# A change to a kernel

A Trainium2 kernel in raw Bass. Each change is traced through the code before it is run; then its result is given, and at the end why.

## The inputs

The reference program's inputs, by name, type and shape:

~~~text
x: float32 [64, 32, 256]
ctx_1024: float32 [64, 257, 256]
L0_xattn_Wq: float32 [256, 256]
L0_xattn_bq: float32 [256]
L0_xattn_Aq: float32 [8, 256]
L0_xattn_Bq: float32 [256, 8]
L0_xattn_Wk: float32 [256, 256]
L0_xattn_bk: float32 [256]
L0_xattn_Ak: float32 [8, 256]
L0_xattn_Bk: float32 [256, 8]
L0_xattn_Wv: float32 [256, 256]
L0_xattn_bv: float32 [256]
L0_xattn_Av: float32 [8, 256]
L0_xattn_Bv: float32 [256, 8]
L0_xattn_Wo: float32 [256, 256]
L0_xattn_bo: float32 [256]
L0_xattn_Ao: float32 [8, 256]
L0_xattn_Bo: float32 [256, 8]
L0_attn_ln1_g: float32 [256]
L0_attn_ln1_b: float32 [256]
L0_attn_ln2_g: float32 [256]
L0_attn_ln2_b: float32 [256]
L0_attn_tm_mu_k: float32 [256]
L0_attn_tm_mu_v: float32 [256]
L0_attn_tm_mu_r: float32 [256]
L0_attn_time_decay: float32 [256]
L0_attn_time_first: float32 [256]
L0_attn_Wk: float32 [256, 256]
L0_attn_Wv: float32 [256, 256]
L0_attn_Wr: float32 [256, 256]
L0_attn_Wo: float32 [256, 256]
L0_attn_router_w: float32 [256, 8]
L0_attn_cm_mu_k: float32 [8, 256]
L0_attn_cm_mu_r: float32 [8, 256]
L0_attn_eWk: float32 [8, 256, 512]
L0_attn_eWv: float32 [8, 512, 256]
L0_attn_eWr: float32 [8, 256, 256]
L0_ffn_w1s: float32 [256, 1024]
L0_ffn_w2s: float32 [256, 1024]
L0_ffn_w3s: float32 [1024, 256]
L0_ffn_W1: float32 [8, 256, 1024]
L0_ffn_W2: float32 [8, 256, 1024]
L0_ffn_W3: float32 [8, 1024, 256]
L0_ffn_Wg: float32 [256, 8]
~~~

## The kernel

This version passes the check below. Parts that the changes do not touch are left out, as marked.

~~~python
from contextlib import ExitStack
import concourse.bass as bass
from concourse import mybir
P = 128
F32 = mybir.dt.float32
BF16 = mybir.dt.bfloat16
I32 = mybir.dt.int32
U32 = mybir.dt.uint32
ALU = mybir.AluOpType
ACT = mybir.ActivationFunctionType
AX = mybir.AxisListType.X
EPS = 1e-5
# ... lines 13 to 39 left out
def perceiver_block(nc, x_in, ctx_n, ctx_t, w_att, lora, early_in, late_in, w_mix,
                    w_moe, w1s, w2s, w3s, W1, W2, W3, Wg, out):
    BATCH, S, D = x_in.shape
    KD = D // P
    G = BATCH * S // P
    BG = P // S
    TC = 2
    TL = TC * P + 1
    KW = TL + S
# ... lines 49 to 54 left out
    TOK = BATCH * S
    SP1 = S + 1
    assert KD == 2 and BG == 4
# ... lines 58 to 60 left out
    with cx, nc.allow_non_contiguous_dma(reason="per-channel vectors, one element a partition"):
        def sb(name, shape, dt=F32, where=cx):
            return where.enter_context(nc.sbuf_tensor(name, shape, dt))
# ... lines 64 to 76 left out
        xz = sb("xz", [P, G, D])
        iota_e = sb("iota_e", [P, E])
        tile_lo = sb("tile_lo", [P, G])
        NT1 = (2 * TOK - E) // P + E
        iota_t = sb("iota_t", [P, NT1])
        iota_bf = sb("iota_bf", [P, P], BF16)
        tile_bf = sb("tile_bf", [P, NT1], BF16)
        chunk_id = sb("chunk_id", [P, G])
        part_id = sb("part_id", [P, 1])
        ws12 = a_x2[:].rearrange("p c d -> p (c d)").rearrange("p (i k h) -> p i k h", i=2, k=KD)
        r2_w = sb("r2_w", [P, KD, E])
        before_m = sb("before_m", [P, P], BF16)
        ones_m = sb("ones_m", [P, P], BF16)
        ones_e = sb("ones_e", [P, E])
        chunk_on = sb("chunk_on", [P, E, G])
        logits2 = sb("logits2", [P, G, E])
        picked = sem("picked")
        def wait_picked(pool, before, s):
            if isinstance(s.n, int):
                pool.wait_ge(picked, before + s.n + 1)
            else:
                pool.drain()
        slot1 = sb("slot1", [P, 2, G], U32)
        gate = sb("gate", [P, 2, G])
        t_w = sb("t_w", [P, 4, KD, D])
        ws3 = t_w[:].rearrange("p i k d -> p (i k d)").rearrange("p (f d) -> p f d", d=D)
        late = sb("late", [P, LATE])
        r_w = late[:, 0:16].rearrange("p (k e) -> p k e", e=E)
        mu = late[:, 16:22].rearrange("p (i k) -> p i k", k=KD)
        g1, b1, wd, u_c, g2_c, b2_c = (late[:, 22 + 2 * i:24 + 2 * i] for i in range(6))
        cm_mu = late[:, 34:34 + 2 * E * KD].rearrange("p (i e k) -> p i e k", i=2, k=KD)
        g2, b2 = (late[:, 66 + D * i:66 + D * (i + 1)] for i in range(2))
        wexp = sb("wexp", [P, KD])
        wneg = sb("wneg", [P, KD])
        e_room = sb("e_room", [P, KD])
        e_top = sb("e_top", [P, 1])
        r_low = sb("r_low", [P, 1])
        zero_rows = sb("zero_rows", [BATCH, D])
        w_tab = sb("w_tab", [P, KD, P])
        rs_2 = sb("rs_2", [P, G])
        st0, mv0, rs0 = (sb(n, [P, 2, w]) for n, w in (("st0", 6), ("mv0", 2), ("rs0", 3)))
        st1, mv1, rs1 = (sb(n, [P, 2, w]) for n, w in (("st1", 6), ("mv1", 2), ("rs1", 5)))
        smx, snm, srec = (sb(n, [P, 2, 1]) for n in ("smx", "snm", "srec"))
        ssum = sb("ssum", [P, 3, 1])
        st3, mv3, rs3 = (sb(n, [P, 2, w]) for n, w in (("st3", 6), ("mv3", 2), ("rs3", 3)))
        CAP_T = TOK // P
        T_ROWS = (E * CAP_T + E) * P
        logits = sb("logits", [P, G, E])
        top = sb("top", [P, G, 8])
        top_at = sb("top_at", [P, 2, 8], U32)
        hot = sb("hot", [P, G, 2, E])
        listed = sb("listed", [P, G, 2], U32)
        moved, moved_a = sb("moved", [P, E]), sb("moved_a", [P, E])
        moved_k, late_k, lim_k = (sb(n, [P, 2 * G]) for n in ("moved_k", "late_k", "lim_k"))
        mask = sb("mask", [P, 2, E], BF16)
# ... lines 132 to 139 stand in the diff
        taken_a, lim_a = sb("taken_a", [P, E + 1]), sb("lim_a", [P, E])
# ... lines 141 to 147 stand in the diff
        FLOATS_B = 10768
        arena_a = sb("arena_a", [P, FLOATS_A], F32, moe_scope)
        arena_b = sb("arena_b", [P, FLOATS_B], F32, moe_scope)
        class Carve:
            def __init__(self, arena, size, at=0):
                self.arena, self.size, self.at = arena, size, at
            def take(self, *shape):
                n = 1
                for d in shape:
                    n *= d
                lo, self.at = self.at, self.at + n
                assert self.at <= self.size, (self.at, self.size)
                flat = self.arena[:, lo:self.at]
                if len(shape) == 1:
                    return flat
                names = " ".join("abcd"[:len(shape)])
                return flat.rearrange(f"p ({names}) -> p {names}", **{"abcd"[i]: d for i, d in enumerate(shape)})
        N3 = 3
        in_a = Carve(arena_a, FLOATS_A)
        kT = [in_a.take(BG, KD, KW) for _ in range(N3)]
        ctx_sb = in_a.take(N3, BG * TC * D + D)
        KEY_F, VAL_F = BG * KD * KW, BG * TC * D + D
        assert in_a.at == N3 * (KEY_F + VAL_F) and N3 * KEY_F + VAL_F >= E * KD * FK
        early = in_a.take(EARLY)
        bq_c, bk_c = early[:, 0:KD], early[:, KD:2 * KD]
        bv_b, bo_b = early[:, 4:4 + D], early[:, 4 + D:4 + 2 * D]
        hn, v_own, o_nat = (in_a.take(2, D) for _ in range(3))
        hnT, qT, oT = (in_a.take(2, KD, P) for _ in range(3))
        prob = in_a.take(2, KW)
        probT = in_a.take(2, 3, P)
        w_T = in_a.take(4, KD, D)
        lora_sb = Carve(arena_b, FLOATS_B).take(8, D)[0:R]
        EI = 4
        in_b = Carve(arena_b, FLOATS_B)
        z_in = in_b.take(2, D)
        xn = [in_b.take(KD, BG, SP1) for _ in range(2)]
        pp, dk, e1b, e2b, e_in, evb, num, den, rw = (in_b.take(2, D) for _ in range(9))
        aa = in_b.take(2, D)
        z3, ei = in_b.take(2, D), in_b.take(EI, D)
        zT3 = in_b.take(2, KD, P)
        bb, er = in_b.take(D), in_b.take(2, D)
        rise, xm = in_b.take(KD, P), in_b.take(2, 3, KD, P)
        NM = 3
        in_a = Carve(arena_a, FLOATS_A)
        ewk_sb = in_a.take(E, KD * FK)
        ewv_sb = in_a.take(E, FKC * D)
        ewr_sb = xz[:].rearrange("p c d -> p (c d)").rearrange("p (e k) -> p e k", e=E)
        pair, y = in_a.take(NM, 2 * D), in_a.take(NM, D)
        wk_e = in_a.take(2, KD * FK)
        in_b = Carve(arena_b, FLOATS_B)
        prevT, diffT, xk, xr = (in_b.take(2, KD * P) for _ in range(4))
        assert in_b.at <= 4 * D + 2 * KD * BG * SP1 + 2 * D
        h_relu = sb("h_relu", [P, 2, FK], F32, moe_scope)
        hT = sb("hT", [P, 2, FK], F32, moe_scope)
        sig = sb("sig", [P, 2, D], F32, moe_scope)
        scratch = sb("scratch", [P, NT1 * E], F32, moe_scope)
# ... lines 204 to 212 stand in the diff
            return one_sems[-1]
        def sems1(names):
            return (sem1(n) for n in names.split())
        ld_w, ld_e, ld_lora, ld_y = sems1("ld_w ld_e ld_lora ld_y")
        X_PARTS = ((0, 1), (1, 4), (4, 8), (8, 12), (12, 16))
        ld_x = [sem1(f"ld_x{i}") for i in range(len(X_PARTS))]
        ld_kt = [sem1(f"ld_kt{i}") for i in range(N3)]
        ld_ctx = [sem1(f"ld_ctx{i}") for i in range(N3)]
        po_id, dv_set, pe_lora, wneg_done, po_mix = sems1("po_id dv_set pe_lora wneg_done po_mix")
        pe_h, pe_q, pe_v, pe_s, pe_pt, pe_o, pe_ot, pe_w = sems1("pe_h pe_q pe_v pe_s pe_pt pe_o pe_ot pe_w")
        dv_st0, dv_xm, dv_v, dv_max, dv_o, dv_x1, dv_st1 = sems1("dv_st0 dv_xm dv_v dv_max dv_o dv_x1 dv_st1")
        ac_hn, ac_a, ac_h, ac_q, ac_exp, ac_pt, ac_ot = sems1("ac_hn ac_a ac_h ac_q ac_exp ac_pt ac_ot")
        po_v0, po_p0, po_r0, po_v1, po_r1, po_m1, po_s1, po_t1, po_r2, po_xb = sems1("po_v0 po_p0 po_r0 po_v1 po_r1 po_m1 po_s1 po_t1 po_r2 po_xb")
        ld_moe_r, ld_moe_k, ld_moe_v = sems1("ld_moe_r ld_moe_k ld_moe_v")
        ei_out = [sem1(f"ei_out{i}") for i in range(EI)]
        zero_out, zero_tab_out = sems1("zero_out zero_tab_out")
        pe_z, pe_k, pe_vv, pe_r, pe_x, pe_e, pe_l, pe_rank, pe_tot = sems1(
            "pe_z pe_k pe_vv pe_r pe_x pe_e pe_l pe_rank pe_tot")
        ac_zin, ac_xn, ac_eb, ac_e, ac_er, ac_z3, ac_zT, ac_lg = sems1(
            "ac_zin ac_xn ac_eb ac_e ac_er ac_z3 ac_zT ac_lg")
        dv_dk, dv_aa, dv_ev, dv_den2, dv_rw, dv_x2, dv_mv, dv_mask, dv_prod, dv_slot, dv_map = sems1(
            "dv_dk dv_aa dv_ev dv_den2 dv_rw dv_x2 dv_mv dv_mask dv_prod dv_slot dv_map")
        po_set, po_num, po_v3, po_p3, po_r3, po_eg, po_ei, po_sum, po_tab = sems1(
            "po_set po_num po_v3 po_p3 po_r3 po_eg po_ei po_sum po_tab")
        m_pa, m_pr, m_ph, m_py, m_ap, m_asig, m_arelu, m_awk = sems1("m_pa m_pr m_ph m_py m_ap m_asig m_arelu m_awk")
        m_dd, m_dx, m_dsq, m_dy, m_mu, m_gap = sems1("m_dd m_dx m_dsq m_dy m_mu m_gap")
        m_pick = [sem1(f"m_pick{i}") for i in range(2 * NM + NT1 // NM)]
        m_got = [sem1(f"m_got{i}") for i in range(NM)]
        m_put = [sem1(f"m_put{i}") for i in range(NM)]
        m_x12, dv_map_a, dv_cnt_a, pe_tot_a, po_tab_a = sems1("m_x12 dv_map_a dv_cnt_a pe_tot_a po_tab_a")
        rt_consts = sem("rt_consts")
        ld_s = sem("ld_s")
# ... lines 245 to 251 stand in the diff
        TA = 9
        assert 2 * CUT - E + 1 >= TA
        MOE_AT = G + LAG
        MSTEPS = NT1 + 3
        def of_seq(t):
            return t.rearrange("p (j s) -> p j s", s=S)
        def upto(sem_of, eng, n):
            if n > 0:
                eng.wait_ge(sem_of, min(n, G))
        bMT, bMR, bMH, bMY = bS, bWV, bQR, bVV
        def picked_by(n):
            if n < NM:
                return m_pick[n], 16
            if TA <= n < TA + NM:
                return m_pick[NM + n - TA], 16
            return m_pick[2 * NM + n // NM], 16 * NM
        def mapped(eng, n):
            if n in (0, TA):
                eng.wait_ge(dv_map if n else dv_map_a, 1)
        def moe_pick(sp, tiles):
            for n in tiles:
                mapped(sp, n)
                if n == 0:
                    sp.wait_ge(po_tab_a, 2 * 16 * CUT)
                if n == TA:
                    sp.wait_ge(po_tab, 2 * 16 * (G - CUT))
                at = sp.value_load(place1[0:1, n:n + 1], min_val=0, max_val=T_ROWS // P - 1)
                sp.dma_start(pick[:, n], tab_e[bass.ds(at * P, P), :]).then_inc(picked_by(n)[0], 16)
        def moe_pool(pool):
            def gather(n):
                mapped(pool, n)
                if n in (0, TA):
                    for i in range(EI):
                        pool.wait_ge(ei_out[i], OUT_PER * len(range(i, G if n else CUT, EI)))
                if n == 0:
                    pool.wait_ge(zero_out, 16)
                    pool.wait_ge(dv_x1, G)
                e = pool.value_load(expert1[0:1, n:n + 1], min_val=0, max_val=E - 1)
# ... lines 290 to 299 stand in the diff
                                   allow_small_or_imprecise_dtypes=True).then_inc(rt_consts, 1)
                iota(iota_bf[:], [[1, P]], 0)
                iota(tile_bf[:], [[1, NT1]], 0)
                iota(chunk_id[:], [[1, G]], 0)
                iota(part_id[:], [[0, 1]], 1)
                nc.gpsimd.memset(chunk_on[:], 1.0)
                pool.drain()
                nc.gpsimd.memset(chunk_on[:, :, 0:1], 0.0).then_inc(rt_consts, 1)
            def step(m):
                n = m + NM
                if n < NT1:
                    gather(n)
                c = m - TA
                if 0 <= c < G:
                    if c == 0:
                        pool.wait_ge(dv_x2, G)
                        pool.wait_ge(ac_z3, G)
                    nc.gpsimd.tensor_tensor(x1[:, c], x1[:, c], a_x2[:, c], ALU.add).then_inc(m_x12, 1)
                if m == NT1 - NM:
                    routing_constants()
# ... lines 320 to 326 stand in the diff
                for q in range(2 * KD):
                    last = nc.tensor.transpose(bMT[:, q * P:(q + 1) * P], pair[:, n % NM, q * P:(q + 1) * P], ident[:])
                last.then_inc(m_pa, 1)
            def hidden(n):
                pe.wait_ge(m_dx, n + 1)
                pe.wait_ge(m_awk, n + 1)
                if n == 0:
                    pe.wait_ge(ac_er, G)
                need(pe, m_dsq, n)
                for f in range(FKC):
                    for k in range(KD):
                        last = nc.tensor.matmul(bMH[:, f * P:(f + 1) * P],
                                                wk_e[:, n % 2, k * FK + f * P:k * FK + (f + 1) * P],
                                                xk[:, n % 2, k * P:(k + 1) * P], start=k == 0, stop=k == KD - 1)
                last.then_inc(m_ph, 1)
            def receptance(n):
                mapped(pe, n)
                e = pe.value_load(expert1[0:1, n:n + 1], min_val=0, max_val=E - 1)
                if n == 0:
                    pe.wait_ge(dv_x1, G)
                    pe.wait_ge(dv_v, G)
                    pe.wait_ge(ld_moe_r, 16 * 3)
                need(pe, m_asig, n)
                for k in range(KD):
                    last = nc.tensor.matmul(bMR[:, 0:D], xr[:, n % 2, k * P:(k + 1) * P],
                                            ewr_sb[:, e, k * D:(k + 1) * D], start=k == 0, stop=k == KD - 1)
                last.then_inc(m_pr, 1)
            def down(n):
                e = pe.value_load(expert1[0:1, n:n + 1], min_val=0, max_val=E - 1)
                if n == 0:
                    pe.wait_ge(dv_ev, G)
                    pe.wait_ge(ld_moe_k, 16 * 4)
                    pe.wait_ge(ld_moe_v, 16 * 3)
                pe.wait_ge(m_dsq, n + 1)
                need(pe, m_dy, n)
                for f in range(FKC):
                    last = nc.tensor.matmul(bMY[:, 0:D], hT[:, n % 2, f * P:(f + 1) * P],
                                            ewv_sb[:, e, f * D:(f + 1) * D], start=f == 0, stop=f == FKC - 1)
                last.then_inc(m_py, 1)
            def step(m):
                if m < NT1:
                    turned(m)
                if 0 <= m - 1 < NT1:
                    hidden(m - 1)
                    receptance(m - 1)
                if 0 <= m - 2 < NT1:
                    down(m - 2)
            return step
        def moe_scalar(act):
            def copies(n):
                if n == 0:
                    act.wait_ge(pe_z, G)
                    act.wait_ge(pe_r, G)
                    act.wait_ge(dv_x1, G)
                    act.wait_ge(ld_moe_k, 16 * 4)
# ... lines 382 to 395 left out
            def store(n):
                act.wait_ge(m_dy, n + 1)
                act.dma_start(rows_y[n * P:(n + 1) * P, :], y[:, n % NM]).then_inc(m_put[n % NM], 16)
            def step(m):
                if m == 0:
                    nc.scalar.preload_act_table(ACT.Sigmoid)
                if m < NT1:
                    copies(m)
                if 0 <= m - 1 < NT1:
                    units(m - 1)
                if 0 <= m - 3 < NT1:
                    store(m - 3)
                if m == TA + 1:
# ... lines 409 to 412 left out
        def moe_vector(dve):
            def row_numbers():
# ... lines 415 to 425 left out
                nc.vector.tensor_scalar(lim_a[:], iota_e[:], float(TOK), None, ALU.mult)
                dve.drain()
                nc.vector.tensor_scalar(moved[:], moved[:], float(TA), None, ALU.add)
# ... lines 429 to 432 left out
                nc.vector.tensor_tensor(moved_a[:], moved_a[:], moved[:], ALU.subtract)
                dve.drain()
                spread(moved_k, moved[:])
                spread(late_k, moved_a[:])
                spread(lim_k, lim_a[:])
                at = listed[:].rearrange("p g k -> p (g k)")
                nc.vector.tensor_tensor(lim_k[:], lim_k[:], at, ALU.is_gt)
                dve.drain()
                nc.vector.tensor_tensor(late_k[:], late_k[:], lim_k[:], ALU.mult)
                dve.drain()
                nc.vector.tensor_tensor(moved_k[:], moved_k[:], late_k[:], ALU.add)
                dve.drain()
                nc.vector.scalar_tensor_tensor(slot1[:].rearrange("p k g -> p g k"),
                                               moved_k[:].rearrange("p (g k) -> p g k", k=2), float(P), listed[:],
                                               ALU.mult, ALU.add)
            def mixed(n):
                dve.wait_ge(m_ap, n + 1)
                nc.vector.tensor_tensor(diffT[:, n % 2], bMT[:, KD * P:], prevT[:, n % 2], ALU.subtract).then_inc(m_dd, 1)
                dve.drain()
                dve.wait_ge(m_mu, n + 1)
                need(dve, m_pr, n - 1)
                for i, o in enumerate((xk, xr)):
                    for k in range(KD):
                        h = slice(k * P, (k + 1) * P)
                        last = nc.vector.scalar_tensor_tensor(o[:, n % 2, h], diffT[:, n % 2, h],
                                                              mu_e[:, n % NM, i, k:k + 1], prevT[:, n % 2, h],
                                                              ALU.mult, ALU.add)
                last.then_inc(m_dx, 1)
            def squared(n):
                dve.wait_ge(m_arelu, n + 1)
                need(dve, m_py, n - 1)
                nc.vector.tensor_tensor(hT[:, n % 2], bMH[:], h_relu[:, n % 2], ALU.mult).then_inc(m_dsq, 1)
            def gated(n):
                dve.wait_ge(m_py, n + 1)
                dve.wait_ge(m_asig, n + 1)
                need(dve, m_put[n % NM], n // NM * 16)
                nc.vector.tensor_tensor(y[:, n % NM], bMY[:, 0:D], sig[:, n % 2], ALU.mult).then_inc(m_dy, 1)
            def step(m):
                if m < NT1:
                    mixed(m)
                if 0 <= m - 1 < NT1:
                    squared(m - 1)
                if 0 <= m - 2 < NT1:
                    gated(m - 2)
                if m == TA:
                    row_numbers()
            return step
        def mix_sync(sp):
            def load_x(i):
                lo, hi = X_PARTS[i]
                sp.dma_start(xz[:, lo:hi], x_nat[:, lo:hi]).then_inc(ld_x[i], 16)
            def load_keys(n):
                need(sp, pe_s, n - N3 + 1)
                sp.dma_start(kT[n % N3].rearrange("p j k t -> p (j k) t")[:, :, 0:TL],
# ... lines 487 to 496 stand in the diff
            load_x(1)
            load_keys(1)
            sp.dma_start(late[:], late_in).then_inc(ld_y, 16)
            sp.dma_start(t_w[:].rearrange("p i k o -> p (i k o)"), w_mix).then_inc(ld_y, 16)
            load_keys(2)
            load_x(2)
            for s in range(STEPS):
                n, g = s + N3, live(s - LAG - 4)
                if n in (5, 8):
                    load_x(3 if n == 5 else 4)
                if n < G:
# ... lines 508 to 514 stand in the diff
                if s == MOE_AT - 2:
                    moe_pick(sp, range(TA))
            sp.dma_start(r2_w[:], Wg.rearrange("(k p) e -> p k e", p=P)).then_inc(ld_s, 16)
            moe_pick(sp, range(TA, NT1))
            sp.wait_ge(m_x12, G)
            for i, w in enumerate((w1s, w2s)):
                sp.dma_start(ws12[:, i], w.rearrange("(k p) h -> p k h", p=P)).then_inc(ld_s, 16)
            sp.dma_start(ws3, w3s.rearrange("(f p) d -> p f d", p=P)).then_inc(ld_s, 16)
            for i in range(NM):
                sp.wait_ge(m_put[i], NT1 // NM * 16)
        def mix_pool(pool):
            nc.gpsimd.memset(ident[:], 0.0)
            nc.gpsimd.memset(eps_pow[:], -0.5)
            pool.drain()
            nc.gpsimd.affine_select(out=ident[:], in_=ident[:], compare_op=ALU.not_equal, fill=1.0,
                                    base=0, pattern=[[-1, P]], channel_multiplier=1).then_inc(po_id, 1)
            pool.wait_ge(ld_e, 16)
            def time_mix_constants():
                pool.wait_ge(ld_y, 16 * 2)
                nc.gpsimd.memset(zero_rows[:], 0.0)
                nc.gpsimd.memset(zero_tab[:], 0)
                nc.gpsimd.memset(w_tab[:], 0.0)
                pool.wait_ge(wneg_done, 1)
                nc.gpsimd.memset(e_top[:], E_TOP)
                nc.gpsimd.memset(r_low[:], R_LOW)
                nc.gpsimd.tensor_tensor(e_room[:], wexp[:], u_c, ALU.subtract)
                pool.drain()
                nc.gpsimd.tensor_scalar(e_room[:], e_room[:], E_TOP, None, ALU.add)
                for k in range(KD):
                    nc.gpsimd.tensor_scalar(w_tab[:, k], w_tab[:, k], wneg[:, k:k + 1], None, ALU.add)
                pool.drain()
                nc.gpsimd.memset(w_tab[:].rearrange("p k (j s) -> p (k j) s", s=S)[:, :, S - 1:S], NEG).then_inc(po_mix, 1)
            def routing_constants():
                nc.gpsimd.memset(ones_m[:], 1.0)
                nc.gpsimd.memset(before_m[:], 1.0)
                nc.gpsimd.memset(earlier[:, 0], 0.0)
                nc.gpsimd.memset(ones_e[:], 1.0)
                pool.drain()
                nc.gpsimd.affine_select(out=before_m[:], in_=before_m[:], compare_op=ALU.is_gt, fill=0.0, base=0,
                                        pattern=[[1, P]], channel_multiplier=-1)
                nc.gpsimd.iota(iota_e[:], [[1, E]], base=0, channel_multiplier=0, allow_small_or_imprecise_dtypes=True)
                nc.gpsimd.iota(tile_lo[:], [[P, G]], base=0, channel_multiplier=0, allow_small_or_imprecise_dtypes=True)
# ... lines 557 to 563 stand in the diff
                nc.gpsimd.memset(dk.rearrange("p r (q s) -> p (r q) s", s=S)[:, :, 0:1], -NEG)
                nc.gpsimd.memset(bb[:, 0:1], 0.0)
                nc.gpsimd.memset(aa[:, :, 0:1], 0.0).then_inc(po_set, 1)
            def rstd0(n):
                r = rs0[:, n % 2]
                pool.wait_ge(dv_st0, n + 1)
                need(pool, ac_hn, n - 1)
                nc.gpsimd.tensor_scalar(r[:, 0:1], mv0[:, n % 2, 1:2], EPS, None, ALU.add).then_inc(po_v0, 1)
                pool.wait_ge(po_v0, n + 1)
                nc.gpsimd.tensor_tensor(r[:, 1:2], r[:, 0:1], eps_pow[:], ALU.pow).then_inc(po_p0, 1)
                pool.wait_ge(po_p0, n + 1)
                nc.gpsimd.tensor_scalar(r[:, 2:3], mv0[:, n % 2, 0:1], -1.0, r[:, 1:2], ALU.mult, ALU.mult).then_inc(po_r0, 1)
            def rstd1(n):
                v, r = mv1[:, n % 2, 1:2], rs1[:, n % 2]
                pool.wait_ge(dv_st1, n + 1)
                need(pool, ac_a, n - 1)
                nc.gpsimd.tensor_scalar(r[:, 0:1], v, EPS, None, ALU.add).then_inc(po_v1, 1)
                pool.wait_ge(po_v1, n + 1)
                nc.gpsimd.tensor_tensor(r[:, 1:2], r[:, 0:1], eps_pow[:], ALU.pow).then_inc(po_r1, 1)
                pool.wait_ge(po_r1, n + 1)
                nc.gpsimd.tensor_scalar(r[:, 4:5], mv1[:, n % 2, 0:1], -1.0, r[:, 1:2], ALU.mult, ALU.mult).then_inc(po_m1, 1)
                nc.gpsimd.tensor_scalar(r[:, 2:3], v, r[:, 1:2], r[:, 1:2], ALU.mult, ALU.mult).then_inc(po_s1, 1)
                pool.wait_ge(po_s1, n + 1)
                nc.gpsimd.tensor_scalar(r[:, 3:4], r[:, 2:3], EPS, None, ALU.add).then_inc(po_t1, 1)
                pool.wait_ge(po_t1, n + 1)
                nc.gpsimd.tensor_tensor(rs_2[:, n:n + 1], r[:, 3:4], eps_pow[:], ALU.pow).then_inc(po_r2, 1)
            def with_bias(n):
                pool.wait_ge(ac_hn, n + 1)
                nc.gpsimd.tensor_tensor(xz[:, n], xz[:, n], bo_b, ALU.add).then_inc(po_xb, 1)
            def rstd3(n):
                r = rs3[:, n % 2]
                pool.wait_ge(dv_mv, n + 1)
                need(pool, ac_z3, n - 1)
                nc.gpsimd.tensor_scalar(r[:, 0:1], mv3[:, n % 2, 1:2], EPS, None, ALU.add).then_inc(po_v3, 1)
                pool.wait_ge(po_v3, n + 1)
                nc.gpsimd.tensor_tensor(r[:, 1:2], r[:, 0:1], eps_pow[:], ALU.pow).then_inc(po_p3, 1)
                pool.wait_ge(po_p3, n + 1)
                nc.gpsimd.tensor_scalar(r[:, 2:3], mv3[:, n % 2, 0:1], -1.0, r[:, 1:2], ALU.mult, ALU.mult).then_inc(po_r3, 1)
            def numerator(n):
                pool.wait_ge(dv_ev, n + 1)
                nc.gpsimd.tensor_tensor(num[:, n % 2], num[:, n % 2], aa[:, n % 2], ALU.add).then_inc(po_num, 1)
            def normed(n):
                pool.wait_ge(ac_z3, n + 1)
                need(pool, ei_out[n % EI], n // EI * OUT_PER)
                nc.gpsimd.tensor_tensor(ei[:, n % EI], z3[:, n % 2], g2, ALU.mult).then_inc(po_eg, 1)
                pool.wait_ge(po_eg, n + 1)
                nc.gpsimd.tensor_tensor(ei[:, n % EI], ei[:, n % EI], b2, ALU.add).then_inc(po_ei, 1)
            def count(n):
                pool.wait_ge(dv_mask, n + 1)
                need(pool, pe_rank, n)
                need(pool, po_sum, n)
                if n > CUT:
                    pool.wait_ge(pe_tot_a, 1)
                nc.gpsimd.tensor_tensor(earlier[:, (n + 1) % 2], earlier[:, n % 2], mask[:, n % 2], ALU.add).then_inc(po_sum, 1)
            def list_tokens(n):
                if n == 0:
                    pool.wait_ge(zero_tab_out, 16)
                pool.wait_ge(dv_slot, n + 1)
# ... lines 622 to 628 stand in the diff
                a, c = live(s), live(s - 2)
                w, g, h, i = (live(s - LAG - k) for k in (2, 4, 5, 6))
                if g is not None:
                    rstd3(g)
                if live(s + 1) is not None:
                    rstd0(s + 1)
                if w is not None:
                    numerator(w)
                if i is not None:
                    list_tokens(i)
                if g is not None:
                    normed(g)
                if h is not None:
                    count(h)
                if a is not None:
                    with_bias(a)
                if c is not None:
                    rstd1(c)
                if s == 1:
                    time_mix_constants()
                if s == 2:
                    routing_constants()
                if s == MOE_AT - 1:
                    for n in range(NM):
                        gather(n)
                if s >= MOE_AT:
                    moe(s - MOE_AT)
            for m in range(STEPS - MOE_AT, MSTEPS):
                moe(m)
        def mix_tensor(pe):
            pe.wait_ge(ld_lora, 16)
            for i in range(4):
                for ki in range(KD):
                    last = nc.tensor.matmul(lora_bank[i][:, ki * D:(ki + 1) * D], lora_sb[:, i, ki * P:(ki + 1) * P],
                                            lora_sb[:, 4 + i], start=True, stop=True)
                last.then_inc(pe_lora, 1)
            pe.wait_ge(po_id, 1)
            def hidden_T(n):
                pe.wait_ge(ac_hn, n + 1)
                if n == 0:
                    pe.wait_ge(dv_set, ZERO_SET + 1)
                need(pe, ac_h, n)
                need(pe, ac_ot, n - 2)
                need(pe, ac_xn, n - LAG)
                need(pe, ac_zT, n - LAG - 4)
                for k in range(KD):
                    last = nc.tensor.transpose(bT[:, k * P:(k + 1) * P], hn[:, n % 2, k * P:(k + 1) * P], ident[:])
                last.then_inc(pe_h, 1)
            def out_T(n):
                pe.wait_ge(dv_o, n + 1)
                upto(ac_h, pe, n + 3)
                need(pe, ac_ot, n)
                for k in range(KD):
                    last = nc.tensor.transpose(bT[:, k * P:(k + 1) * P], o_nat[:, n % 2, k * P:(k + 1) * P], ident[:])
                last.then_inc(pe_ot, 1)
# ... lines 684 to 721 left out
            def scores(n):
# ... lines 723 to 726 left out
                for k in range(KD):
                    for j in range(BG):
                        last = nc.tensor.matmul(bS[j * S:(j + 1) * S, 0:KW], qT[:, n % 2, k, j * S:(j + 1) * S],
                                                kT[n % N3][:, j, k], start=k == 0, stop=k == KD - 1)
                last.then_inc(pe_s, 1)
            def prob_T(n):
# ... lines 733 to 737 left out
                for j in range(BG):
                    last = nc.tensor.matmul(bPL[j * S:(j + 1) * S, TC * P + j * S:TC * P + (j + 1) * S],
                                            prob[:, n % 2, TL:KW], ident[:, j * S:(j + 1) * S], start=True, stop=True)
# ... lines 741 to 772 left out
            def attended(n):
# ... lines 774 to 779 left out
                for c in range(TC):
                    for j in range(BG):
                        last = nc.tensor.matmul(bXO[j * S:(j + 1) * S, 0:D], probT[:, n % 2, c, j * S:(j + 1) * S],
# ... lines 783 to 785 left out
            def keys(n):
# ... lines 787 to 790 left out
                if n >= CUT + 5:
                    pe.wait_ge(dv_cnt_a, 1)
                product(n, 0, bK).then_inc(pe_k, 1)
            def ranks(n):
# ... lines 795 to 798 left out
                if n == CUT:
# ... lines 800 to 850 left out
        def mix_scalar(act):
# ... lines 852 to 937 left out
            def scaled_in(n):
# ... lines 939 to 942 left out
                for k in range(KD):
                    last = nc.scalar.activation(xn[n % 2][:, k, :, 1:SP1], of_seq(bT[:, k * P:(k + 1) * P]),
# ... lines 945 to 1025 left out
        def mix_vector(dve):
# ... lines 1027 to 1041 left out
            def attended(n):
                dve.wait_ge(pe_o, n + 1)
                need(dve, pe_ot, n - 1)
                nc.vector.scalar_tensor_tensor(o_nat[:, n % 2], ctx_sb[:, n % N3, BG * TC * D:], prob[:, n % 2, TL - 1:TL],
# ... lines 1046 to 1058 left out
            def change(n):
# ... lines 1060 to 1062 left out
                now, prev = (xn[n % 2][:, :, :, o:o + S].rearrange("p k j s -> p (k j) s") for o in (1, 0))
                nc.vector.tensor_tensor(of_seq(rise.rearrange("p k t -> p (k t)")), now, prev, ALU.subtract)
            def mixed(n):
                need(dve, pe_r, n - 1)
                for i in range(3):
                    for k in range(KD):
                        last = nc.vector.scalar_tensor_tensor(of_seq(xm[:, n % 2, i, k]), of_seq(rise[:, k]), mu[:, i, k:k + 1],
                                                              xn[n % 2][:, k, :, 0:S], ALU.mult, ALU.add)
# ... lines 1071 to 1075 left out
            def key_rise(n):
                need(dve, ac_e, n - 1)
                nc.vector.tensor_tensor(of_seq(dk[:, n % 2])[:, :, 1:S], of_seq(bK[:, 0:D])[:, :, 1:S],
                                        of_seq(pp[:, n % 2])[:, :, 0:S - 1], ALU.subtract).then_inc(dv_dk, 1)
# ... lines 1080 to 1130 left out
            def slots(n):
                nc.vector.scalar_tensor_tensor(listed[:, n], top_at[:, n % 2, 0:2], float(TOK), rank[:],
                                               ALU.mult, ALU.add).then_inc(dv_slot, 1)
            def tile_map_a():
# ... lines 1135 to 1142 left out
                nc.vector.tensor_tensor(cmp_te[:, 0:TA], end_a[:].unsqueeze(1).to_broadcast([P, TA, E]),
                                        iota_t[:, 0:TA].unsqueeze(2).to_broadcast([P, TA, E]), ALU.is_le)
                nc.vector.tensor_tensor(start_a[:], end_a[:], full_a[:], ALU.subtract)
                dve.drain()
                nc.vector.reduce_sum(te_f[:, 0:TA], cmp_te[:, 0:TA], AX)
                nc.vector.tensor_scalar(lim_a[:], start_a[:], float(TA), None, ALU.min)
                dve.drain()
                nc.vector.tensor_scalar(expert1[:, 0:TA], te_f[:, 0:TA], float(E - 1), None, ALU.min)
                nc.vector.tensor_tensor(cmp_te[:, 0:TA], cmp_te[:, 0:TA],
                                        full_a[:].unsqueeze(1).to_broadcast([P, TA, E]), ALU.mult)
                nc.vector.scalar_tensor_tensor(te_f[:, 0:TA], te_f[:, 0:TA], float(CAP_T), iota_t[:, 0:TA],
                                               ALU.mult, ALU.add)
                dve.drain()
                nc.vector.reduce_sum(tb_f[:, 0:TA], cmp_te[:, 0:TA], AX)
                nc.vector.scalar_tensor_tensor(taken_a[:, 0:E], end_a[:], float(TA), lim_a[:], ALU.min, ALU.subtract)
                dve.drain()
                nc.vector.tensor_tensor(place1[:, 0:TA], te_f[:, 0:TA], tb_f[:, 0:TA], ALU.subtract).then_inc(dv_map_a, 1)
            def tile_map():
                left = NT1 - TA
# ... lines 1162 to 1177 left out
                nc.vector.tensor_scalar(expert1[:, TA:NT1], te_f[:, 0:left], float(E - 1), None, ALU.min)
# ... lines 1179 to 1185 left out
                nc.vector.scalar_tensor_tensor(place1[:, TA:NT1], te_f[:, 0:left], taken_a[:, 0:1], tb_f[:, 0:left],
# ... lines 1187 to 1198 left out
            for s in range(STEPS):
# ... lines 1200 to 1269 left out
                if h == CUT:
# ... lines 1271 to 1297 left out
        def routing(tag, choices, tiles, scores_in, softmax, table, tile_expert, slot_of, weights, pool_work=None, unit=None):
            with ExitStack() as rs:
# ... lines 1300 to 1310 left out
                n_tiles, t_end, base = rb("n_tiles", [P, E]), rb("t_end", [P, E]), rb("base", [P, E])
# ... lines 1312 to 1314 left out
                slot_f, slot_i = rb("slot_f", [P, choices, G]), rb("slot_i", [P, choices, G], I32)
                q_i, r_i = rb("q_i", [P, choices, G], I32), rb("r_i", [P, choices, G], I32)
# ... lines 1317 to 1325 left out
                with nc.Block() as block:
# ... lines 1327 to 1355 left out
                    def _(dve):
# ... lines 1357 to 1402 left out
                        tt(base[:], t_end[:], n_tiles[:], ALU.subtract)
                        step(nc.vector.tensor_scalar(base[:], base[:], float(P), None, ALU.mult))
                        tt(run_ec[:], run_ec[:], tot_ec[:], ALU.subtract)
                        tt(run_ec[:], run_ec[:], over_g(base[:]), ALU.add)
# ... lines 1407 to 1443 left out
        NT2 = most_tiles(TOK)
        HH = HC // 2
        rows_z = nc.dram_tensor("rows_z", [TOK, D], F32).ap()
        rows_f = nc.dram_tensor("rows_f", [NT2 * P, D], F32).ap()
        table2 = sb("table2", [P, NT2], U32)
        expert2 = sb("expert2", [P, NT2], I32)
# ... lines 1450 to 1492 left out
        with ExitStack() as cs:
            NC = KEPT
            def cb(name, shape, dt=F32):
                return sb(name, shape, dt, cs)
            pick = cb("pick_c", [P, NC, 2], U32)
# ... lines 1498 to 1506 left out
            with nc.Block() as block:
                @block.sync
                def _(sp):
                    def body(s):
                        sp.wait_ge(dv_z, s.n + 1)
                        sp.dma_start(rows_z[bass.ds(s.n * P, P), :], z4[:, s.slot]).then_inc(put[s.slot], 16)
# ... lines 1513 to 1516 left out
                def _(pool):
                    def body(s):
                        a, b = s.back(0, G), s.back(1, G)
                        if a:
                            need(pool, dv_x, a.n - NC + 1)
                            nc.gpsimd.tensor_copy(pick[:, a.slot], slot1[:, :, a.n]).then_inc(picked, 1)
                            wait_picked(pool, 0, a)
                            for k, t in enumerate((ya, yb2)):
                                nc.gpsimd.indirect_dma_start(out=t[:, a.slot], out_offset=None, in_=rows_y[:, :],
                                                             in_offset=bass.IndirectOffsetOnAxis(ap=pick[:, a.slot, k:k + 1], axis=0)
# ... lines 1527 to 1567 left out
                def _(dve):
                    def body(s):
                        a, b, u, v = s.back(0, G), s.back(1, G), s.back(1, SHARED_C), s.back(3, SHARED_C)
                        if a:
                            dve.wait_ge(got[a.slot], a.lap * 32 + 32)
                            nc.vector.scalar_tensor_tensor(xz[:, a.n], ya[:, a.slot], gate[:, 0, bass.ds(a.n, 1)],
                                                           x1[:, a.n], ALU.mult, ALU.add)
                            dve.drain()
                            nc.vector.scalar_tensor_tensor(xz[:, a.n], yb2[:, a.slot], gate[:, 1, bass.ds(a.n, 1)],
# ... lines 1577 to 1600 left out
        with ExitStack() as fs:
            NF = 2
            NG = 4
            NZ = 4
# ... lines 1605 to 1610 left out
            pick = fb("pick_f", [P, NZ, 1], U32)
# ... lines 1612 to 1630 left out
            with nc.Block() as block:
                @block.sync
                def _(sp):
                    def load_w12(s):
                        e = sp.value_load(expert2[0:1, bass.ds(s.n, 1)], min_val=0, max_val=E - 1)
# ... lines 1636 to 1641 left out
                    def load_w3(s):
                        e = sp.value_load(expert2[0:1, bass.ds(s.n, 1)], min_val=0, max_val=E - 1)
# ... lines 1644 to 1659 left out
                def _(pool):
                    def body(s):
                        need(pool, pe_z, s.n - NZ + 1)
                        nc.gpsimd.tensor_copy(pick[:, s.slot], table2[:, bass.ds(s.n, 1)]).then_inc(picked, 1)
                        wait_picked(pool, G, s)
                        nc.gpsimd.indirect_dma_start(out=zr[:, s.slot], out_offset=None, in_=rows_z[:, :],
                                                     in_offset=bass.IndirectOffsetOnAxis(ap=pick[:, s.slot], axis=0)
# ... lines 1667 to 1670 left out
                    for c in range(G):
                        need(pool, e_sum, c - NG + 1)
                        nc.gpsimd.indirect_dma_start(out=yg[:, c], out_offset=None, in_=rows_f[:, :],
                                                     in_offset=bass.IndirectOffsetOnAxis(ap=slot2[:, 0, c:c + 1], axis=0)
# ... lines 1675 to 1709 left out
                def _(act):
# ... lines 1711 to 1717 left out
                    def store(s):
                        act.wait_ge(ge.dv_y, unit_r(s)[0] + 1)
                        act.dma_start(rows_f[bass.ds(s.n * P, P), :], yr[:, s.offset % 2]).then_inc(put[s.offset % 2], 16)
# ... lines 1721 to 1761 left out
def laid_out(inputs):
# ... lines 1763 to 1768 left out
    D = x.shape[2]
    G = x.shape[0] * x.shape[1] // P
    BG = P // x.shape[1]
# ... lines 1772 to 1778 left out
    by_chunk = ctx.reshape(G, BG, T + 1, D)
    main, last = by_chunk[:, :, :T], by_chunk[:, :, T]
    main = main.reshape(G, BG, P, T // P, D)
    nat = main.transpose(0, 2, 1, 3, 4).reshape(G, P, -1)
    last_rows = np.repeat(last, P // BG, axis=1)
    order = main.transpose(0, 1, 3, 2, 4).reshape(G, BG, T, D)
    order = np.concatenate([order, last[:, :, None]], axis=2)
    ctx_t = order.reshape(G, BG, T + 1, D // P, P).transpose(0, 4, 1, 3, 2)
    arrays = {
        "x": x,
        "ctx_n": np.concatenate([nat, last_rows], axis=2),
        "ctx_t": ctx_t.reshape(G, P, -1),
        "w_att": np.stack([in_k(att["W" + n].T) for n in "qkvo"], axis=1).reshape(P, -1),
        "lora": np.concatenate([att["A" + n] for n in "qkvo"] + [att["B" + n].T for n in "qkvo"], axis=1),
        "early": np.concatenate([col(att["bq"]), col(att["bk"]), row(att["bv"]), row(att["bo"])], axis=1),
        "late": np.concatenate([in_k(tm["router_w"]).reshape(P, -1)] + [col(tm["tm_mu_" + n]) for n in "kvr"]
                               + [col(tm[n]) for n in ("ln1_g", "ln1_b", "time_decay", "time_first", "ln2_g", "ln2_b")]
                               + [tm["cm_mu_" + n].reshape(-1, P).T for n in "kr"]
                               + [row(tm["ln2_g"]), row(tm["ln2_b"])], axis=1),
        "w_mix": np.stack([in_k(tm["W" + n]) for n in "kvro"], axis=1).reshape(P, -1),
# ... lines 1799 to 1803 left out
    arrays["w_moe"] = np.concatenate(packed, axis=1)
# ... lines 1805 to 1807 left out
def kernel(**inputs):
# ... lines 1809 to 1813 left out
    for name, a in laid_out(inputs).items():
        arrays[f"in_{name}_dram"] = a
        args.append(nc.dram_tensor(f"in_{name}_dram", a.shape, _mybir.dt.from_np(a.dtype), kind="ExternalInput").ap())
    shape = inputs['x'].shape
    args.append(nc.dram_tensor("out_0_dram", shape, _mybir.dt.float32, kind="ExternalOutput").ap())
# ... lines 1819 to 1821 left out
~~~

## The check

Each version is built for the chip and then run in the instruction-level simulator with its race detector on. The run must end, and the outputs must be finite and agree with the reference within bounds. A version can fail by a data race, a semaphore race, a deadlock, NaN or inf, wrong values, a read of memory that it has not written, or a refusal by the build. The simulator fills memory that was never written with NaN and refuses most reads of bytes that still belong to an earlier tile. The race detector takes semaphore waits and drains, with what follows from them, as order. Queue order serves between TensorE's matmuls and transposes, except in the row-tile case below; on another engine it does not order a compute instruction's write after an earlier compute instruction's read, whatever the distance. It also counts as data races, when nothing orders them, two engines on one PSUM bank and 32-partition quadrant, reads included; two matmuls from different row tiles of one tiling mode into one bank and quadrant; and two Pool instructions in which different Q7 cores both read or both write the same 16 partitions, the cores being counted from each operand's start partition. A wait on an engine's compute instruction covers its earlier compute instructions. Most reads of SBUF or PSUM bytes last written under another tensor's name are refused, padding included.

## Change 1, to the kernel above

~~~diff
--- before.py
+++ after.py
@@ -132,8 +132,8 @@
         earlier = sb("earlier", [P, 2, E], BF16)
         hot_rank = sb("hot_rank", [P, 2, E])
         rank = sb("rank", [P, 2])
-        token = sb("token", [P, G], I32)
-        zero_tab = sb("zero_tab", [P, T_ROWS // P], I32)
+        token = sb("token", [P, G, 2], I32)
+        zero_tab = sb("zero_tab", [P, T_ROWS // P * 2], I32)
         lead = sb("lead", [P, G])
         n_tiles, t_end, tile_w = sb("n_tiles", [P, E]), sb("t_end", [P, E]), sb("tile_w", [P, E])
         full_a, end_a, start_a = (sb(n, [P, E]) for n in ("full_a", "end_a", "start_a"))
@@ -141,7 +141,7 @@
         tile_hi = sb("tile_hi", [P, G])
         te_f, tb_f = sb("te_f", [P, NT1]), sb("tb_f", [P, NT1])
         expert1, place1 = sb("expert1", [P, NT1], I32), sb("place1", [P, NT1], I32)
-        pick = sb("pick", [P, NT1, 1], I32)
+        pick = sb("pick", [P, NT1, 2], I32)
         mu_e = sb("mu_e", [P, 3, 2, KD])
         moe_scope = cx.enter_context(ExitStack())
         FLOATS_A = 22880 - 2048
@@ -204,9 +204,10 @@
         cmp_eg = scratch[:, 0:E * G].rearrange("p (e g) -> p e g", g=G)
         cmp_te = scratch[:].rearrange("p (t e) -> p t e", e=E)
         hot_moved = scratch[:, 0:2 * G * E].rearrange("p (g e) -> p g e", e=E)
-        rows_e = nc.dram_tensor("rows_e", [TOK, 2 * D], F32).ap()
+        rows_e = nc.dram_tensor("rows_e", [BATCH * SP1, D], F32)
+        seqs_e = rows_e.ap().rearrange("(b s) d -> b s d", s=SP1)
         rows_y = nc.dram_tensor("rows_y", [NT1 * P, D], F32).ap()
-        tab_e = nc.dram_tensor("tab_e", [T_ROWS, 1], I32).ap()
+        tab_e = nc.dram_tensor("tab_e", [T_ROWS, 2], I32).ap()
         one_sems = []
         def sem1(name):
             one_sems.append(nc.alloc_semaphore(name))
@@ -245,7 +246,7 @@
         bT, bQR, bS, bPL, bWV, bXO, bK, bVV = banks
         lora_bank = (bT, bQR, bS, bWV)
         ZERO_SET = 1
-        OUT_PER = 16 * (1 + BG)
+        OUT_PER = 16 * BG
         LAG = 3
         STEPS = G + LAG + 6
         CUT = 8
@@ -290,10 +291,12 @@
                 need(pool, m_dx, n - NM + 1)
                 pool.wait_ge(*picked_by(n))
                 nc.gpsimd.tensor_copy(mu_e[:, n % NM], cm_mu[:, :, e]).then_inc(m_mu, 1)
-                rows = rows_e[0:CUT * P, :] if n < TA else rows_e[:, :]
-                nc.gpsimd.indirect_dma_start(out=pair[:, n % NM], out_offset=None, in_=rows,
-                                             in_offset=bass.IndirectOffsetOnAxis(ap=pick[:, n], axis=0)
-                                             ).then_inc(m_got[n % NM], 16)
+                rows = (CUT if n < TA else G) * BG * SP1 - 1
+                for i in range(2):
+                    nc.gpsimd.indirect_dma_start(out=pair[:, n % NM, i * D:(i + 1) * D], out_offset=None,
+                                                 in_=rows_e.ap()[0:rows + 1, :],
+                                                 in_offset=bass.IndirectOffsetOnAxis(ap=pick[:, n, i:i + 1], axis=0)
+                                                 ).then_inc(m_got[n % NM], 16)
             def routing_constants():
                 def iota(t, pattern, channel):
                     nc.gpsimd.iota(t, pattern, base=0, channel_multiplier=channel,
@@ -320,7 +323,7 @@
             return gather, step
         def moe_tensor(pe):
             def turned(n):
-                pe.wait_ge(m_got[n % NM], n // NM * 16 + 16)
+                pe.wait_ge(m_got[n % NM], n // NM * 32 + 32)
                 if n == 0:
                     pe.wait_ge(ac_exp, G)
                 need(pe, m_dd, n)
@@ -487,10 +490,8 @@
                              ctx_t[n].rearrange("p (q t) -> p q t", t=TL)).then_inc(ld_kt[n % N3], 16)
             def store_normed(n):
                 sp.wait_ge(po_ei, n + 1)
-                sp.dma_start(rows_e[n * P:(n + 1) * P, D:2 * D], ei[:, n % EI]).then_inc(ei_out[n % EI], 16)
                 for j in range(BG):
-                    r = n * P + j * S
-                    sp.dma_start(rows_e[r + 1:r + S, 0:D], ei[j * S:j * S + S - 1, n % EI]).then_inc(ei_out[n % EI], 16)
+                    sp.dma_start(seqs_e[n * BG + j, 1:SP1], ei[j * S:(j + 1) * S, n % EI]).then_inc(ei_out[n % EI], 16)
             load_x(0)
             sp.dma_start(w_T.rearrange("p i k o -> p (i k o)"), w_att).then_inc(ld_w, 16)
             load_keys(0)
@@ -508,7 +509,7 @@
                     load_keys(n)
                 if s == 2:
                     sp.wait_ge(po_mix, 1)
-                    sp.dma_start(rows_e.rearrange("(b s) d -> b s d", s=S)[:, 0, 0:D], zero_rows[:]).then_inc(zero_out, 16)
+                    sp.dma_start(seqs_e[:, 0], zero_rows[:]).then_inc(zero_out, 16)
                     sp.dma_start(tab_e.rearrange("(p f) o -> p (f o)", p=P), zero_tab[:]).then_inc(zero_tab_out, 16)
                 if g is not None:
                     store_normed(g)
@@ -557,7 +558,8 @@
                 nc.gpsimd.iota(tile_hi[:], [[P, G]], base=P, channel_multiplier=0, allow_small_or_imprecise_dtypes=True)
                 nc.gpsimd.memset(taken_a[:], 0.0)
                 nc.gpsimd.iota(iota_t[:], [[1, NT1]], base=0, channel_multiplier=0, allow_small_or_imprecise_dtypes=True)
-                nc.gpsimd.iota(token[:], [[P, G]], base=0, channel_multiplier=1)
+                for j in range(BG):
+                    nc.gpsimd.iota(token[j * S:(j + 1) * S], [[BG * SP1, G], [1, 2]], base=j * SP1, channel_multiplier=1)
                 pool.wait_ge(pe_lora, 4)
                 for t in xn:
                     nc.gpsimd.memset(t[:, :, :, 0:1], 0.0)
@@ -622,7 +624,7 @@
                 for k in range(2):
                     nc.gpsimd.indirect_dma_start(out=tab_e[:, :],
                                                  out_offset=bass.IndirectOffsetOnAxis(ap=listed[:, n, k:k + 1], axis=0),
-                                                 in_=token[:, n:n + 1], in_offset=None).then_inc(po_tab_a if n < CUT else po_tab, 16)
+                                                 in_=token[:, n], in_offset=None).then_inc(po_tab_a if n < CUT else po_tab, 16)
             gather, moe = moe_pool(pool)
             rstd0(0)
             for s in range(STEPS):
~~~

### Trace

1. Hunks in order.
- `token` becomes [P, G, 2], `zero_tab` becomes [P, T_ROWS // P * 2].
- `pick` becomes [P, NT1, 2].
- `rows_e` becomes [BATCH * SP1, D] with the view `seqs_e`; `tab_e` becomes [T_ROWS, 2].
- `OUT_PER` goes from 80 to 64; it is counted on `ei_out`.
- `gather` issues two indirect DMAs into the halves of `pair`, each adding 16 to `m_got`.
- `turned` waits on `m_got` in steps of 32.
- `store_normed` drops the 128-partition store and writes S rows per sequence.
- The zero-row store goes to `seqs_e[:, 0]`.
- `token` is filled by four iotas on partition slices.
- `list_tokens` scatters `token[:, n]`, two values per row.

2. Numbers. `BG == 4` and `KD == 2` give S = 32, SP1 = 33, D = 256. `X_PARTS` ends at 16, so G = 16, TOK = 2048, BATCH = 64. `r_w` is 16 values of (k e), so E = 8. NT1 = (4096 - 8) // 128 + 8 = 39, CAP_T = 16, T_ROWS = 136 * 128 = 17408. `rows_e` has 64 * 33 = 2112 rows. SBUF growth per partition is 64 + 544 + 156 = 764 bytes. The total cannot be formed, since allocations and the `sb` neighbours of lines 64 to 76 are left out.

3. Values in `token`. For slice j, local partition s, chunk g, column i, the iota gives j*33 + s + 132*g + i, if the channel term counts from the slice's first partition. That is row (4g + j)*33 + s + i. Token s of sequence b is stored at `seqs_e[b, 1:SP1]`, row 33b + s + 1. So i = 1 is the token and i = 0 is the one before it, or the zero row 33b when s = 0. This matches the old layout, with the previous token in columns 0:D and the current one in D:2D. Chunk 0, partition 0 gives (0, 1). Chunk 7, partition 127 gives (1054, 1055). Chunk 15, partition 127 gives (2110, 2111).

4. Does `channel_multiplier=1` count from the slice start or from partition 0? The Trainium skill does not say. Under the absolute reading, slice j gains 32j. Chunk 7, partition 127 would then give 1151, outside the 1056-row source of step 6, and chunk 15 would give 2207, outside the tensor. This stays open, and no printed line decides it.

5. Neighbours of the four iotas on Pool. Before them stand `memset(taken_a)` and `iota(iota_t)`, both starting at partition 0, with no drain in between. After them come `pool.wait_ge(pe_lora, 4)`, a wait on TensorE, and memsets of `xn`, `dk`, `bb` and `aa`, again from partition 0 with no drain. The check counts Q7 cores from each operand's start partition. `token[0:32]` puts cores 0 and 1 on partitions 0-31, as the full-width instructions do. `token[32:64]` starts at 32, so cores 0 and 1 write partitions 32-47 and 48-63. `iota(iota_t)` just before it writes those partitions with cores 2 and 3. For j = 2, cores 0 and 1 write 64-95, against cores 4 and 5. For j = 3 they write 96-127, against cores 6 and 7.
Does anything order these pairs? The last `pool.drain()` in `routing_constants` precedes `affine_select`, and none follows the iota loop. The Trainium skill, "GPSIMD Engine Reference", warns that consecutive Pool instructions are no barrier between the cores, because each core moves on once its own share is done. The check's rule names two Pool instructions in which different cores both write the same 16 partitions, and it asks for the same partitions, not the same bytes. The old iota covered `token[:]` from partition 0, so every block had its own core. The new iotas for j = 1, 2, 3 meet the rule, at `s == 2`, on every schedule.

6. Gather bounds. For n < TA, rows = 8*4*33 - 1 = 1055, so the source is rows 0:1056, and the largest early index is 1055. For n ≥ 9, rows = 2111 and the source is all 2112 rows. Unlisted table entries are zero and fetch row 0, written by the `zero_out` DMA, which `gather(0)` waits for with `pool.wait_ge(zero_out, 16)`. That DMA writes row 33b for all 64 sequences from `zero_rows` [64, 256]. Every source row therefore has a writer under the name `rows_e`.

7. `ei_out` counts. The removed store carried one increment of 16 and no wait; `sp.wait_ge(po_ei, n + 1)` remains. Four DMAs give 64 per chunk. `gather(0)` waits for 64 * 2 = 128 per slot, chunks 0 to 7. Could chunk 8 contribute earlier increments? `normed(8)` first does `need(pool, ei_out[0], 2 * 64)`, so 128 is reached before chunk 8's stores issue, and the value belongs to chunks 0 and 4 alone. `gather(9)` waits for 256. Stores for chunks 8 to 15 touch rows 1057 and above, outside the early source. Each store reads `ei` from partition 32j over 32 partitions, where it read 31 before.

8. `m_got` counts. Slot 0 serves n = 0, 3, ..., 36. `turned(0)` waits for 32, `turned(3)` for 64, `turned(38)` for 12*32 + 32 = 416 on slot 2. The Trainium skill, "DMA: Bandwidth & Descriptors", warns that two DMAs in flight on one semaphore can fill each other's count. Here the wait asks for the full sum of both. `gather(3)` issues only after `need(pool, m_dx, 1)`, which follows `m_ap`; the lines linking `m_ap` to `turned(0)` are partly left out. The two DMAs write disjoint columns, 0:256 and 256:512.

9. The table. `zero_tab` is [128, 272] and the view `p (f o)` of `tab_e` is 136 * 2 = 272 wide. `moe_pick` copies [128, 2] into `pick[:, n]`, and `pick[:, n, i:i + 1]` is one int32 per partition at a 4-byte offset. The scatter still issues two DMAs per chunk, so 2*16*8 = 256 holds for `po_tab_a` and `po_tab`. `list_tokens(0)` runs at s = 9 behind `dv_slot`. Whether that chain covers `po_set`, which follows the iotas, lies in lines left out.

10. Weighing. Counts, bounds and shapes close in steps 6 to 9. The fault of step 5 arises at `s == 2` on every schedule, well before the first gather is issued at s = 18. The channel question of step 4 is only possible and would surface later, as an out-of-bounds or wrong-row gather. A refusal of the sliced iota by the build is not shown by any printed line. The forecast is a data race between the partition-offset `token` iotas and the neighbouring full-width Pool writes.

Verdict before the run: it fails with a data race (chance of passing: 22 in 100).

### Result

The version failed with a data race.

~~~text
RaceCondition: Serialization hazard (Pool instruction with Q7 core 2 writing SBUF partitions 32-47 then Pool instruction with Q7 core 0 writing SBUF partitions 32-47): the earlier instruction is Pool instruction #49 and engine Pool is only synchronized with Pool instructions through #43 when the current instruction issues; two Q7 cores both reading, or both writing, the same 16 SBUF partitions at the same time can corrupt data and hang the Pool engine (seen on trn2 hardware). Make the Pool engine wait for the earlier instruction's completion before it issues the current one.
Earlier instruction:
I-884 :  PL Iota out=[dt.float32@iota_t_set:[[39, 128], [1, 39]]] pattern=[[1, 39]] base=0 channel_multiplier=0 
Current instruction:
I-886 :  PL Iota out=[dt.int32@token_set+1024:[[32, 32], [1, 32]]] pattern=[[132, 16], [1, 2]] base=33 channel_multiplier=1 
~~~

## Trying a fix

Step 5 found this: core 2 of #49, `iota_t`, and core 0 of the `base=33` iota (j = 1) share partitions 32-47, with Pool synchronized only through #43. A drain before the loop cures that; one after it covers the full-width `xn` memsets, the same slip.

~~~diff
--- before.py
+++ after.py
@@ -559,6 +559,8 @@
                 nc.gpsimd.memset(taken_a[:], 0.0)
                 nc.gpsimd.iota(iota_t[:], [[1, NT1]], base=0, channel_multiplier=0, allow_small_or_imprecise_dtypes=True)
+                pool.drain()
                 for j in range(BG):
                     nc.gpsimd.iota(token[j * S:(j + 1) * S], [[BG * SP1, G], [1, 2]], base=j * SP1, channel_multiplier=1)
+                pool.drain()
                 pool.wait_ge(pe_lora, 4)
                 for t in xn:
~~~

The drains order the four iotas against the full-width writes on both sides. Among themselves the iotas touch disjoint 32-partition blocks, so no drain is needed inside the loop. No count or space changes, and a drain waits only for earlier Pool work. The remaining risk is a hidden second fault: the channel base of the sliced iota from step 4, or the gather chains resting on left-out lines. A pass is likely. Chance of passing: 83 in 100.

The patched version passed the check.

The run confirms that ordering the sliced `token` iotas against their Pool neighbours cures the reported hazard, in the simulator and not on a chip. The change is kept whole. The patch gives up the overlap between Q7 cores at its two drains. The drain after the loop was not tested alone; the `xn` memsets it guards had raised no message of their own, though the same core count applies to them.

## Why change 1 failed

By the check and the message, two different Q7 cores writing the same 16 partitions need an order between them, whichever tensors they write. Before the change the one iota covered `token[:]` from partition 0, so each block of 16 partitions kept one core across its neighbours. The message says the hazard can corrupt data and hang the Pool engine, as seen on trn2.

The trace in hindsight. The forecast before the run was right, and step 5 decided it. The patched version keeps the same iota arguments and passes, so the doubt of step 4 is settled for the simulator: the channel counts from the slice start. The build accepts the sliced iota. Steps 2, 8 and 9 left points open on left-out lines (space, the `m_ap` link, the chain from `po_set` to `dv_slot`); the patched version leaves those lines unchanged and raises no fault there.

To carry over. When a Pool instruction is split into slices that start at other partitions, count the Q7 cores from each operand's start partition. Where different cores both write, or both read, the same 16 partitions in two Pool instructions, look for a drain or a wait that orders the two, before and after the slices, even when they touch other tensors or do not stand side by side.
